# A change to a kernel

A Trainium2 kernel in raw Bass. Each change is traced through the code before it is run; then its result is given, and at the end why.

## The inputs

From the reference program:

~~~python
kernel_name = 'mk_conv_preact_d1_conv_nhwc16_r2_6c1e6b'
_drawn_inputs = setup_inputs
def setup_inputs(seed: int=0):
    np.random.seed(seed)
    _w = jnp.asarray
    def _rec_inputs():
        import jax
        import jax.numpy as jnp
        _gk = jax.random.key(seed)
        x = -0.0002928 + 1 * jax.random.normal(jax.random.fold_in(_gk, 1), (8, 256, 32, 16), jnp.float32)
        return x
    x = _rec_inputs()
    def _L0_conv_setup():
        import jax, jax.numpy as jnp
        import numpy as np
        B, S, C_IN, M = (8, 256, 32, 16)
        C_OUT, N_HEADS = (32, 8)
        C_H = C_OUT * N_HEADS
        def _mv_linear(x, W, b):
            return jnp.einsum('oc,bscm->bsom', W, x) + b[None, None, :, None]
        key = jax.random.key(seed)
        ks = jax.random.split(key, 9)
        scale = 0.02
        return {'x': jax.random.normal(ks[0], (B, S, C_IN, M), dtype=jnp.float32), 'Wq': jax.random.normal(ks[1], (C_H, C_IN), dtype=jnp.float32) * scale, 'bq': jnp.zeros((C_H,), dtype=jnp.float32), 'Wk': jax.random.normal(ks[2], (C_H, C_IN), dtype=jnp.float32) * scale, 'bk': jnp.zeros((C_H,), dtype=jnp.float32), 'Wv': jax.random.normal(ks[3], (C_H, C_IN), dtype=jnp.float32) * scale, 'bv': jnp.zeros((C_H,), dtype=jnp.float32), 'Wo': jax.random.normal(ks[4], (C_OUT, C_H), dtype=jnp.float32) * scale, 'bo': jnp.zeros((C_OUT,), dtype=jnp.float32)}
    _L0_conv_all = _L0_conv_setup()
    _L0_conv_in = {k: v for k, v in _L0_conv_all.items() if k in ('Wq', 'bq', 'Wk', 'bk', 'Wv', 'bv', 'Wo', 'bo')}
    del _L0_conv_all
    return {'x': x, 'L0_conv_Wq': _L0_conv_in['Wq'], 'L0_conv_bq': _L0_conv_in['bq'], 'L0_conv_Wk': _L0_conv_in['Wk'], 'L0_conv_bk': _L0_conv_in['bk'], 'L0_conv_Wv': _L0_conv_in['Wv'], 'L0_conv_bv': _L0_conv_in['bv'], 'L0_conv_Wo': _L0_conv_in['Wo'], 'L0_conv_bo': _L0_conv_in['bo']}
def setup_inputs(seed=0):
    import zlib
    import numpy as np
    out = dict(_drawn_inputs(seed))
    spreads = {'L0_conv_bq': (0.0, 0.388),
     'L0_conv_bk': (0.0, 0.338),
     'L0_conv_bv': (0.0, 0.1),
     'L0_conv_bo': (0.0, 0.1)}
    factors = {'L0_conv_Wq': 8.0, 'L0_conv_Wk': 3.111}
    for name, (base, spread) in spreads.items():
        noise = np.random.default_rng([zlib.crc32(name.encode()), seed]).standard_normal(out[name].shape)
        drawn = base * np.exp(spread * noise) if base else spread * noise
        out[name] = jnp.asarray(drawn.astype(out[name].dtype))
    for name, factor in factors.items():
        out[name] = (out[name] * factor).astype(out[name].dtype)
    return out
~~~

## The kernel

This version passes the check below. Parts that the changes do not touch are left out, as marked.

~~~python
import numpy as np
from contextlib import ExitStack
import concourse.bass as bass
from concourse import mybir
B, S, C, M = 8, 256, 32, 16
CH = 256
G = 8
P = 128
Q = P // C
T = M // Q
SC = S // P
HC = CH // P
PER_GROUP = S * C * (M // G)
EPS = 1e-5
NP = 3
ST = NP * (C + 1)
DIAG = 0
# ... lines 18 to 49 stand in the diff
            return j
    return None
def shape_constants():
# ... lines 53 to 56 left out
    for hf in range(2):
        rows = (p // C) % 2 == hf
        k[rows, MEAN + hf * P:MEAN + (hf + 1) * P] = -1.0 / (PER_GROUP * C)
# ... lines 60 to 66 stand in the diff
    k[p, PAIR + p // (2 * C)] = 1.0
    return k
# ... lines 69 to 74 left out
def build(nc, x_rows, x_cols, wq_stack, wk_rep, bk_rep, wv, wo, bv, bo_rep, consts, later, y_cols):
    f32 = mybir.dt.float32
    f32r = mybir.dt.float32r
    ALU = mybir.AluOpType
# ... lines 79 to 85 stand in the diff
    with ctx:
        def sb(name, shape, dt=f32):
            return ctx.enter_context(nc.sbuf_tensor(name, shape, dt))
        def bank(name):
            return ctx.enter_context(nc.psum_tensor(name, [P, 512], f32))
        def sem(name):
            return ctx.enter_context(nc.semaphore(name))
        k_sb = sb("k_sb", [P, NCONST])
        k2_sb = sb("k2_sb", [P, NLATER])
        wq_raw = sb("wq_raw", [ST, CH])
# ... lines 96 to 98 left out
        wk_sb = sb("wk_sb", [P, CH])
        bk_sb = sb("bk_sb", [P, CH])
        wv_sb = sb("wv_sb", [P, HC, C])
        wo_sb = sb("wo_sb", [P, HC, C])
        wobv = sb("wobv", [P, HC, C])
        bv_sb = sb("bv_sb", [P, HC])
# ... lines 105 to 110 stand in the diff
        xcT = sb("xcT", [P, 2, T, S])
# ... lines 112 to 114 left out
        nmT = sb("nmT", [P, B, T])
        gram = sb("gram", [P, T, C + 1])
# ... lines 117 to 121 left out
        gnorm = sb("gnorm", [P, 2, T, C])
        ssum = sb("ssum", [P, 2, T])
        sblk = sb("sblk", [P, 2, Q, T])
        t_sb = sb("t_sb", [P, 2, T + 1, CH])
# ... lines 126 to 128 left out
        rowsum = sb("rowsum", [P, NE // Q, Q, HC])
        e_sb = sb("e_sb", [P, NE, HC, CH])
        recip = sb("recip", [P, T, Q, HC, C])
        a_sb = sb("a_sb", [P, CH])
        aT = sb("aT", [P, HC, M])
        ws = sb("ws", [P, HC, T, Q, C])
        wn = sb("wn", [P, T, C])
        wf = sb("wf", [P, 2, T, C])
        beff = sb("beff", [P, 2, T])
        yb = sb("yb", [P, 2, T, S])
        s_bank = [bank(f"s_bank{i}") for i in range(NS)]
        acc = bank("acc")
        bx = bank("bx")
# ... lines 142 to 147 stand in the diff
        xT_loaded = [sem(f"xT_loaded{j}") for j in range(B)]
# ... lines 149 to 163 left out
        gram_done = sem("gram_done")
# ... lines 165 to 169 left out
        rs2_done = sem("rs2_done")
# ... lines 171 to 177 stand in the diff
        hi_done = sem("hi_done")
# ... lines 179 to 185 left out
        inverted = sem("inverted")
        summed = sem("summed")
        acc_read = sem("acc_read")
        a_mm = sem("a_mm")
        a_done = sem("a_done")
        ws_done = sem("ws_done")
        xcT_done = sem("xcT_done")
        w_mm = sem("w_mm")
# ... lines 194 to 217 stand in the diff
                          ).then_inc(stacked_first[g][q], 16)
        def low_first(eng, q, g):
            eng.dma_start(stack[2 * C:3 * C, 0, q, 2 * g:2 * g + 2, :].bitcast(f32),
                          t_parts[C * q:C * q + C, 0, 1, 2 * g:2 * g + 2, :].bitcast(f32)
                          ).then_inc(stacked_first[g][q], 16)
        def bias(eng, side, part):
            dst = stack[NP * C:NP * C + 2, side] if part == 0 else stack[NP * C + 2:ST, side]
            src = t_parts[0:2 * M, side, 0, T, :] if part == 0 else t_parts[0:M, side, 1, T, :]
            eng.dma_start(dst.bitcast(f32), src.bitcast(f32)).then_inc(bias_stacked[side], 16)
        diag_m = k_sb[:, DIAG:DIAG + C]
        same_m = k_sb[:, SAME:SAME + P]
# ... lines 229 to 235 stand in the diff
        def _(sp):
            def load_rows(j):
                sp.dma_start(xs[:, j], x_rows[j]).then_inc(xs_loaded[j], 16)
            def load_cols(j):
                sp.dma_start(xT[:, j], x_cols[j]).then_inc(xT_loaded[j], 16)
            def stack_up(j):
                side = j % 2
                after(sp, scores, M * (j - 1))
                sp.wait_ge(hi_done, j)
# ... lines 245 to 253 left out
                bias(sp, side, 0)
                sp.wait_ge(parts_done, j)
                bias(sp, side, 1)
# ... lines 257 to 266 stand in the diff
                sp.wait_ge(hi_first[g], 1)
                for q in range(Q):
                    high_first(sp, q, g)
            sp.wait_ge(lo_first[1], 1)
# ... lines 271 to 273 left out
            for b in range(B):
# ... lines 275 to 280 left out
                if b + 2 < B:
# ... lines 282 to 288 stand in the diff
            sp.wait_ge(y_stored[B % 2], 16 * (B // 2))
            sp.wait_ge(y_stored[(B - 1) % 2], 16 * (B // 2 + 1))
        @block.tensor
        def _(pe):
            def sum_rows(j):
                src = rows_of(pe, j)
                dst = stat_bank(j)
                if j >= 2:
                    pe.wait_ge(vare_done, 1 if j == 2 else j)
# ... lines 298 to 304 stand in the diff
            def mean(j):
                pe.wait_ge(part_done, j + 1)
                dst = stat_bank(j)
                for hf in range(2):
                    mm = nc.tensor.matmul(dst[:, 4 * hf:4 * hf + 4], k_sb[:, MEAN + P * hf:MEAN + P * hf + P],
                                          part[:, :], start=True, stop=True)
                mm.then_inc(mean_mm, 1)
            def gram_of(j):
                pe.wait_ge(mean_done, j + 1)
                if j < 2:
                    pe.wait_ge(centred_by_dve, j + 1)
                if j != 1:
                    pe.wait_ge(centred, max(j, 1))
                if j == 0:
                    pe.wait_ge(set_zeros, 2)
                after(pe, a_done, j - 3)
                dst = stat_bank(j)
                for t in range(T):
                    for ch in range(SC):
                        for q in range(Q):
                            mm = nc.tensor.matmul(dst[C * q:C * q + C, (C + 1) * t:(C + 1) * (t + 1)],
                                                  xc[:, ch, Q * t + q, 0:C], xc[:, ch, Q * t + q, :],
                                                  start=(ch == 0), stop=(ch == SC - 1))
                mm.then_inc(gram_mm, 1)
# ... lines 329 to 363 stand in the diff
                side = b % 2
# ... lines 365 to 373 left out
                for h in range(HC):
                    mm = nc.tensor.matmul(s_bank[p % NS][:, CH * h:CH * h + CH], wq_st[:, P * h:P * h + P],
                                          stack[:, side, p % Q, p // Q, :], start=True, stop=True)
                mm.then_inc(scores, 1)
            def column_sums(b, t, h):
                if h == 0:
                    pe.wait_ge(inverted, T * b + t + 1)
                    if t == 0:
                        after(pe, acc_read, b)
                    if b == 0 and t == 0:
# ... lines 384 to 395 stand in the diff
                pe.wait_ge(vare_done, min(j + 4, B))
                for h in range(HC):
                    mm = nc.tensor.matmul(bx[:, M * h:M * h + M], a_sb[:, P * h:P * h + P], pick_m,
                                          start=True, stop=True)
                mm.then_inc(a_mm, 1)
# ... lines 401 to 439 stand in the diff
                        rows = slice(C * q, C * q + C)
                        nc.tensor.matmul(dst[rows, 0:CH], src[rows, 0:C], src[rows, 0:CH], start=True, stop=True)
            def element(b):
                last = b == B - 1
                at = OUT_LAST if last else OUT_FIRST if b == 1 else OUT
# ... lines 445 to 486 stand in the diff
            keep_busy(s_bank[3], k_sb, 1)
            gram_of(0)
            mean(1)
# ... lines 490 to 504 stand in the diff
            score(0, 1)
            keep_busy(s_bank[3], wk_sb, 1)
            score(0, 2)
            keep_busy(s_bank[3], wk_sb, 1)
            for b in range(B):
                element(b)
            for h in range(HC):
                column_sums(B - 1, T - 1, h)
            keep_busy(s_bank[0], wk_sb, 1)
            a_columns(B - 1)
# ... lines 515 to 521 stand in the diff
                dve.wait_ge(part_mm, j + 1)
                after(dve, mean_mm, j)
                nc.vector.tensor_reduce(part[:, :], stat_bank(j)[:, 0:CH].rearrange("p (g e) -> p g e", g=G // 2),
                                        op=ALU.add, axis=AX.X).then_inc(part_done, 1)
            def read_mean(j):
# ... lines 527 to 533 left out
            def read_gram(j):
                dve.wait_ge(gram_mm, j + 1)
                after(dve, sblk_done, j)
                nc.vector.tensor_copy(gram[:, :, :].rearrange("p t c -> p (t c)"),
                                      stat_bank(j)[:, 0:T * (C + 1)]).then_inc(gram_done, 1)
            def sum_diagonal(j):
                dve.wait_ge(diag_done, j + 1)
                nc.vector.tensor_reduce(trace[:, :], gdiag[:, :, :], op=ALU.add, axis=AX.X).then_inc(trace_done, 1)
            def read_variance(j):
                dve.wait_ge(var_mm, j + 1)
                after(dve, rs_done, j)
                after(dve, ssum_done, j)
                if j == 0:
                    dve.wait_ge(k2_loaded, 16)
# ... lines 548 to 561 stand in the diff
                after(dve, parts_done, j - 2)
                nc.vector.scalar_tensor_tensor(t_sb[0:2 * M, j % 2, T, :], bk_sb[0:2 * M, :], rows_all[0:2 * M, :],
                                               by[0:2 * M, 0:CH], ALU.mult, ALU.add).then_inc(tb_done, 1)
            def high_part(j):
                dve.wait_ge(t_read, T * (j + 1))
                dve.wait_ge(tb_done, j + 1)
                nc.vector.tensor_copy(t_parts[:, j % 2, 0].rearrange("p t n -> p (t n)"),
                                      t_sb[:, j % 2].rearrange("p t n -> p (t n)")).then_inc(hi_done, 1)
            def maximum(b, p):
                dve.wait_ge(scores, M * b + p + 1)
                nc.vector.tensor_reduce(negmax[:, p % NS, :],
                                        s_bank[p % NS][:, :].rearrange("p (h n) -> p h n", h=HC),
# ... lines 574 to 580 stand in the diff
                nc.vector.tensor_copy(a_sb[:, :], acc[:, 0:CH]).then_inc(acc_read, 1)
            def read_a(j):
                dve.wait_ge(a_mm, j + 1)
                after(dve, w_mm, j)
                nc.vector.tensor_copy(aT[:, :, :].rearrange("p h m -> p (h m)"),
                                      bx[:, 0:HC * M]).then_inc(a_done, 1)
            def read_weights(j):
# ... lines 588 to 608 stand in the diff
                last = b == B - 1
                at = OUT_LAST if last else OUT_FIRST if b == 1 else OUT
                for p in range(M):
                    slot = M * b + p
                    if p + LEAD < M:
                        maximum(b, p + LEAD)
                    elif not last:
                        maximum(b + 1, p + LEAD - M)
# ... lines 617 to 650 stand in the diff
            def centre_first(j, parts):
                dve.wait_ge(mean_done, j + 1)
                after(dve, gram_mm, j)
                src = rows_of(dve, j)
                for ch, groups in parts:
                    shift = nm[:, 0:groups, None, None].to_broadcast([P, groups, M // G, C])
                    last = nc.vector.tensor_tensor(
                        xc[:, ch, :, 0:C].rearrange("p (g k) c -> p g k c", g=G)[:, 0:groups],
                        src[:, ch].rearrange("p (g k) c -> p g k c", g=G)[:, 0:groups], shift, ALU.add)
                last.then_inc(centred_by_dve, 1)
# ... lines 661 to 667 left out
            def scaled_first(j):
                dve.wait_ge(vare_done, j + 1)
                nc.vector.reciprocal(rs2[:, :], vare[:, 0:T]).then_inc(rs2_done, 1)
                dve.wait_ge(rs2_done, j + 1)
                nc.vector.tensor_tensor(gnorm[:, j], gram[:, :, 0:C], rs2[:, :, None].to_broadcast([P, T, C]),
                                        ALU.mult).then_inc(gnorm_done, 1)
            def split_first(g):
                dve.wait_ge(t_read, 2 * g + 2)
                rows = t_sb[:, 0, 2 * g:2 * g + 2, :]
                nc.vector.tensor_copy(t_parts[:, 0, 0, 2 * g:2 * g + 2, :], rows).then_inc(hi_first[g], 1)
                dve.wait_ge(hi_first[g], 1)
# ... lines 679 to 689 stand in the diff
            read_mean(1)
            read_variance(0)
# ... lines 692 to 697 stand in the diff
            split_first(0)
            diagonal_first(1)
            read_gram(1)
            sum_diagonal(1)
            sum_groups(2)
# ... lines 703 to 725 left out
            def add_identity_last(j):
                dve.wait_ge(wn_done, j + 1)
                nc.vector.tensor_tensor(wf[:, j % 2], wn[:, :, :], diag_m[:, None, :].to_broadcast([P, T, C]),
                                        ALU.add).then_inc(wf_done, 1)
# ... lines 730 to 736 left out
            read_odd(B - 1)
        @block.scalar
        def _(act):
            def exponentials(b, p):
# ... lines 741 to 774 stand in the diff
            nc.scalar.preload_act_table(ACT.Exp)
            act.wait_ge(bias_split, 1)
            bias(act, 0, 0)
# ... lines 778 to 780 left out
            bias(act, 0, 1)
            for q in range(1, Q):
# ... lines 783 to 789 stand in the diff
                pool.wait_ge(mean_done, j + 1)
                src = rows_of(pool, j)
                shift = nm[:, G // 2:G, None, None].to_broadcast([P, G // 2, M // G, C])
                nc.gpsimd.tensor_tensor(xc[:, 1, :, 0:C].rearrange("p (g k) c -> p g k c", g=G)[:, G // 2:G],
                                        src[:, 1].rearrange("p (g k) c -> p g k c", g=G)[:, G // 2:G], shift,
                                        ALU.add).then_inc(centred, 1)
            def centre_rows(j):
                pool.wait_ge(mean_done, j + 1)
                src = rows_of(pool, j)
# ... lines 799 to 805 left out
            def column_means(j):
                after(pool, mean_cols_done, j)
                nc.gpsimd.tensor_tensor(nm_own[:, :, :], nm[:, :].rearrange("p (t k) -> p t k", k=2),
                                        pair_m[:, None, :].to_broadcast([P, T, 2]), ALU.mult).then_inc(nm_own_done, 1)
# ... lines 810 to 812 left out
            def diagonal(j):
                pool.wait_ge(gram_done, j + 1)
# ... lines 815 to 821 left out
            def scaled_gram(j):
# ... lines 823 to 829 stand in the diff
                pool.wait_ge(rs_done, j + 1)
                after(pool, tb_mm, j)
                after(pool, t_read, T * (j - 1))
                nc.gpsimd.tensor_tensor(ssum[:, j % 2, 0::2], gram[:, 0::2, C], rs[:, j, 0::2], ALU.mult)
# ... lines 834 to 839 left out
            def high_part(j):
                pool.wait_ge(t_read, T * (j + 1))
                pool.wait_ge(tb_done, j + 1)
# ... lines 843 to 849 stand in the diff
                                        ALU.mult, ALU.add).then_inc(wq_split, 1)
                pool.wait_ge(wq_split, 2)
                nc.gpsimd.tensor_tensor(wq_st[:, :], wq_part[:, :], wq_raw[:, :], ALU.add).then_inc(wq_split, 1)
            def split_bias_first():
                pool.wait_ge(tb_done, 1)
                rows = t_sb[0:2 * M, 0, T, :]
                nc.gpsimd.tensor_copy(t_parts[0:2 * M, 0, 0, T, :], rows).then_inc(bias_split, 1)
# ... lines 857 to 859 left out
            def low_part(j):
                pool.wait_ge(hi_done, j)
                nc.gpsimd.tensor_tensor(t_parts[:, j % 2, 1], t_sb[:, j % 2], t_parts[:, j % 2, 0].bitcast(f32),
                                        ALU.subtract).then_inc(parts_done, 1)
# ... lines 864 to 870 stand in the diff
                pool.wait_ge(a_done, j + 1)
                after(pool, w_mm, j)
                nc.gpsimd.tensor_tensor(ws[:, :, :, :, :].rearrange("p h t q c -> p h (t q) c"),
                                        wo_sb[:, :, None, :].to_broadcast([P, HC, M, C]),
                                        aT[:, :, :, None].to_broadcast([P, HC, M, C]), ALU.mult
# ... lines 876 to 884 stand in the diff
            nc.gpsimd.memset(xc[:, :, :, C:C + 1], 1.0).then_inc(set_zeros, 1)
# ... lines 886 to 894 stand in the diff
            scaled_sums(1)
# ... lines 896 to 898 left out
            low_part(1)
# ... lines 900 to 905 stand in the diff
            def element(b):
# ... lines 907 to 931 left out
    x, wq, bq, wk, bk, wv, bv, wo, bo = (np.asarray(a) for a in (
        x, L0_conv_Wq, L0_conv_bq, L0_conv_Wk, L0_conv_bk, L0_conv_Wv, L0_conv_bv, L0_conv_Wo, L0_conv_bo))
# ... lines 934 to 942 left out
        "bo_rep": np.tile(bo, Q)[:, None],
# ... lines 944 to 956 left out
~~~

## The check

Each version is built for the chip and then run in the instruction-level simulator with its race detector on. The run must end, and the outputs must be finite and agree with the reference within bounds. A version can fail by a data race, a semaphore race, a deadlock, NaN or inf, wrong values, a read of memory that it has not written, or a refusal by the build. The simulator fills memory that was never written with NaN and refuses most reads of bytes that still belong to an earlier tile. The race detector takes semaphore waits and drains, with what follows from them, as order. Queue order serves between TensorE's matmuls and transposes, except in the row-tile case below; on another engine it does not order a compute instruction's write after an earlier compute instruction's read, whatever the distance. It also counts as data races, when nothing orders them, two engines on one PSUM bank and 32-partition quadrant, reads included; two matmuls from different row tiles of one tiling mode into one bank and quadrant; and two Pool instructions in which different Q7 cores both read or both write the same 16 partitions, the cores being counted from each operand's start partition. A wait on an engine's compute instruction covers its earlier compute instructions. Most reads of SBUF or PSUM bytes last written under another tensor's name are refused, padding included.

## Change 1, to the kernel above

~~~diff
--- before.py
+++ after.py
@@ -18,32 +18,33 @@
 SAME = DIAG + C
 MEAN = SAME + P
 PICK = MEAN + 2 * P
-ONES = PICK + M
-LOMASK = ONES + C
+LOMASK = PICK + M
 OWN = LOMASK + 1
 PAIR = OWN + Q
 NCONST = PAIR + 2
 SWAP = 0
 EPSILON = SWAP + P
 NLATER = EPSILON + T + 2
-ANCHOR = {2: 7, 3: 22, 4: 36, **{j: M * (j - 2) + 3 for j in range(5, B)}}
+ANCHOR = {2: 8, 3: 22, 4: 36, **{j: M * (j - 2) + 4 for j in range(5, B)}}
 CHAIN = dict(
-    sum_rows=-19, mean=-16, gram=-11, variance=-6, t_product=0, tb_product=5,
-    sum_groups=-18, read_mean=-15, read_gram=-9, sum_diagonal=-8, read_variance=-5,
-    read_t0=1, read_t1=2, read_t2=3, read_t3=4, read_tb=6,
+    sum_rows=-19, mean=-16, gram=-12, variance=-6, t01_product=0, t23_product=1, tb_product=5,
+    sum_groups=-17, read_mean=-15, read_gram=-10, sum_diagonal=-8, read_variance=-5,
+    read_t1=2, read_t3=3, read_t0=4, read_t2=5, read_tb=7,
 )
 EARLY = {
-    2: {**CHAIN, **dict(gram=-7, variance=-4, read_gram=-6, sum_diagonal=-5, read_variance=-3)},
-    3: {**CHAIN, **dict(sum_rows=-17, mean=-14, gram=-10, sum_groups=-16, read_mean=-13)},
-    4: {**CHAIN, **dict(sum_rows=-18, mean=-15, sum_groups=-17, read_mean=-14)},
+    2: {**CHAIN, **dict(gram=-8, read_gram=-7, sum_diagonal=-6, variance=-5, read_variance=-4)},
+    3: {**CHAIN, **dict(sum_rows=-17, mean=-14, gram=-10, sum_groups=-16, read_mean=-13, read_gram=-9)},
+    4: {**CHAIN, **dict(sum_rows=-18)},
 }
-OUT = dict(read_acc=3, a_columns=5, read_a=6, weights=13, read_weights=15,
-           y_product=11, read_even=12, read_odd=12)
-OUT_FIRST = {**OUT, **dict(a_columns=7, read_a=8)}
-OUT_LAST = dict(read_acc=3, a_columns=4, read_a=5, weights=8, read_weights=10,
-                y_product=1, read_even=2, read_odd=3,
-                y_second=12, read_even_second=13, read_odd_second=13)
-BUSY = {(1, 3): 1, (1, 5): 1, (B - 1, 1): 2, (B - 1, 5): 2, (B - 1, 6): 1, (B - 1, 9): 1}
+OUT = dict(read_acc=4, a_columns=5, read_a=6, weights=12, read_weights=13,
+           y01_product=13, read_y0=14)
+OUT_NEXT = dict(y23_product=0, read_y2=1, read_odd=2)
+OUT_FIRST = {**OUT, **dict(a_columns=6, read_a=7)}
+OUT_LAST = dict(read_acc=4, a_columns=5, read_a=6, weights=9, read_weights=10,
+                y01_product=4, y23_product=5, read_y0=5, read_y2=6, read_odd=7,
+                y01_second=12, y23_second=13, read_y0_second=13, read_y2_second=14, read_odd_second=14)
+BUSY = {(0, 1): 1, (0, 2): 1, (0, 3): 1, (0, 5): 1, (1, 3): 1, (1, 5): 1,
+        (B - 1, 3): 1, (B - 1, 8): 1, (B - 1, 9): 1, (B - 1, 11): 1}
 def due(step, slot):
     for j, anchor in ANCHOR.items():
         if slot == anchor + EARLY.get(j, CHAIN)[step]:
@@ -60,7 +61,6 @@
     for m in range(M):
         t, q = m // Q, m % Q
         k[C * (q ^ (t % 2)) + t, PICK + m] = 1.0
-    k[:, ONES:ONES + C] = 1.0
     k[1:2 * C:2, LOMASK] = -1.0
     k[NP * C + 1, LOMASK] = -1.0
     k[p, OWN + p // C] = 1.0
@@ -79,7 +79,7 @@
     ACT = mybir.ActivationFunctionType
     AX = mybir.AxisListType
     NS = 4
-    NE = 2 * Q
+    NE = 3 * Q
     LEAD = 2
     AHEAD = 3
     ctx = ExitStack()
@@ -105,6 +105,7 @@
         bo_sb = sb("bo_sb", [P, 1])
         rows_all = sb("rows_all", [P, 1])
         half = sb("half", [P, T])
+        ones = sb("ones", [P, C])
         xs = sb("xs", [P, B, SC, M, C])
         xT = sb("xT", [P, B, T, S])
         xc = sb("xc", [P, SC, M, C + 1])
@@ -142,6 +143,9 @@
         by = bank("by")
         bz = bank("bz")
         k_loaded = sem("k_loaded")
+        wk_loaded = sem("wk_loaded")
+        bk_loaded = sem("bk_loaded")
+        wq_loaded = sem("wq_loaded")
         k2_loaded = sem("k2_loaded")
         w_loaded = sem("w_loaded")
         xs_loaded = [sem(f"xs_loaded{j}") for j in range(B)]
@@ -171,7 +175,8 @@
         gnorm_done = sem("gnorm_done")
         ssum_done = sem("ssum_done")
         sblk_done = sem("sblk_done")
-        t_mm = sem("t_mm")
+        t01_mm = sem("t01_mm")
+        t23_mm = sem("t23_mm")
         tb_mm = sem("tb_mm")
         t_read = sem("t_read")
         tb_done = sem("tb_done")
@@ -194,24 +199,29 @@
         wn_done = sem("wn_done")
         wf_done = sem("wf_done")
         beff_done = sem("beff_done")
-        y_mm = sem("y_mm")
-        even_read = sem("even_read")
+        y01_mm = sem("y01_mm")
+        y23_mm = sem("y23_mm")
+        y0_read = sem("y0_read")
+        y2_read = sem("y2_read")
         odd_read = sem("odd_read")
         y_stored = [sem(f"y_stored{side}") for side in range(2)]
         def after(eng, s, count):
             if count > 0:
                 eng.wait_ge(s, count)
         def rows_of(eng, j):
-            eng.wait_ge(xs_loaded[j], 16)
+            eng.wait_ge(xs_loaded[j], 32 if j == 0 else 16)
             return xs[:, j]
         def stat_bank(j):
             return acc if j == 1 else bx
         def across(q):
             return slice(C * (q ^ 1), C * (q ^ 1) + C)
-        def odd_t_bank(j):
-            return {0: s_bank[0], 1: acc}.get(j, by)
-        def odd_y_bank(j):
-            return bx if j == B - 1 else by
+        def t_bank(j, t):
+            if j == 0:
+                return (bz, s_bank[0], s_bank[1], s_bank[2])[t]
+            return bz if t % 2 == 0 else acc if j == 1 else by
+        def t_cols(j, t):
+            i = 0 if j == 0 else t // 2
+            return slice(CH * i, CH * i + CH)
         def high_first(eng, q, g):
             part = t_parts[C * q:C * q + C, 0, 0, None, 2 * g:2 * g + 2, :].to_broadcast([C, 2, 2, CH])
             eng.dma_start(stack[0:2 * C, 0, q, 2 * g:2 * g + 2, :].bitcast(f32), part.bitcast(f32)
@@ -229,7 +239,6 @@
         pick_m = k_sb[:, PICK:PICK + M]
         own_m = k_sb[:, OWN:OWN + Q]
         pair_m = k_sb[:, PAIR:PAIR + 2]
-        ones_m = k_sb[:, ONES:ONES + C]
         swap_m = k2_sb[:, SWAP:SWAP + P]
         block = ctx.enter_context(nc.Block())
         @block.sync
@@ -257,10 +266,13 @@
                 for q in range(Q):
                     low(q)
             def store(j):
-                sp.wait_ge(even_read, j + 1)
+                sp.wait_ge(y0_read, j + 1)
+                sp.wait_ge(y2_read, j + 1)
                 sp.wait_ge(odd_read, j + 1)
                 sp.dma_start(y_cols[j], yb[:, j % 2]).then_inc(y_stored[j % 2], 16)
-            for j in range(4):
+            sp.dma_start(xs[:, 0, 0], x_rows[0, :, 0]).then_inc(xs_loaded[0], 16)
+            sp.dma_start(k_sb[:, :], consts).then_inc(k_loaded, 16)
+            for j in range(1, 4):
                 load_rows(j)
             load_cols(0)
             for g in range(2):
@@ -282,7 +294,7 @@
                     stack_up(b + 2)
             store(B - 3)
             store(B - 2)
-            for h, done in ((1, odd_read), (0, even_read)):
+            for h, done in ((1, odd_read), (0, y2_read)):
                 sp.wait_ge(done, B)
                 sp.dma_start(y_cols[B - 1, :, h::2, :], yb[:, (B - 1) % 2, h::2, :]
                              ).then_inc(y_stored[(B - 1) % 2], 16)
@@ -298,7 +310,7 @@
                 for ch in range(SC):
                     for hf in range(2):
                         k = 2 * ch + hf
-                        mm = nc.tensor.matmul(dst[C * k:C * k + C, 0:CH], ones_m,
+                        mm = nc.tensor.matmul(dst[C * k:C * k + C, 0:CH], ones[:, :],
                                               src[:, ch, 8 * hf:8 * hf + 8, :].rearrange("p m c -> p (m c)"),
                                               start=True, stop=True)
                 mm.then_inc(part_mm, 1)
@@ -329,35 +341,33 @@
             def variance(j):
                 pe.wait_ge(gram_done, j + 1)
                 pe.wait_ge(trace_done, j + 1)
+                after(pe, beff_done, j - 3)
                 if j == 0:
                     pe.wait_ge(k2_loaded, 16)
                 nc.tensor.matmul(stat_bank(j)[:, 0:T], same_m, trace[:, :], start=True, stop=True)
                 nc.tensor.matmul(stat_bank(j)[:, T:T + 2], swap_m, gram[:, 1::2, C], start=True, stop=True
                                  ).then_inc(var_mm, 1)
-            def t_product(j):
+            def t_product(j, first, done):
                 pe.wait_ge(gnorm_done, j + 1)
                 after(pe, t_read, T * j)
                 after(pe, tb_done, j)
-                after(pe, beff_done, j - 3)
-                after(pe, even_read, j - 4)
+                after(pe, y2_read, j - 4)
                 after(pe, odd_read, j - 4)
-                odd = odd_t_bank(j)
-                if odd is acc:
+                if j == 1:
                     pe.wait_ge(vare_done, 2)
-                for i in range(2):
-                    cols = slice(CH * i, CH * i + CH)
-                    for q in range(Q):
-                        rows = slice(C * q, C * q + C)
-                        nc.tensor.matmul(bz[rows, cols], gnorm[rows, j % 2, 2 * i, :], wk_sb[rows, :],
-                                         start=True, stop=True)
-                        mm = nc.tensor.matmul(odd[across(q), cols], gnorm[rows, j % 2, 2 * i + 1, :], wk_sb[rows, :],
-                                              start=True, stop=True)
-                mm.then_inc(t_mm, 1)
+                even, odd, cols = t_bank(j, first), t_bank(j, first + 1), t_cols(j, first)
+                for q in range(Q):
+                    rows = slice(C * q, C * q + C)
+                    nc.tensor.matmul(even[rows, cols], gnorm[rows, j % 2, first, :], wk_sb[rows, :],
+                                     start=True, stop=True)
+                    mm = nc.tensor.matmul(odd[across(q), cols], gnorm[rows, j % 2, first + 1, :], wk_sb[rows, :],
+                                          start=True, stop=True)
+                mm.then_inc(done, 1)
             def tb_product(j):
                 pe.wait_ge(sblk_done, j + 1)
                 after(pe, tb_done, j)
                 if j >= 2:
-                    pe.wait_ge(t_read, T * (j + 1))
+                    pe.wait_ge(t_read, T * j + 2)
                 nc.tensor.matmul(by[0:2 * M, 0:CH], sblk[:, :, :, :].rearrange("p k q t -> p (k q t)"), wk_sb[:, :],
                                  start=True, stop=True).then_inc(tb_mm, 1)
             def score(b, p):
@@ -384,12 +394,13 @@
                         pe.wait_ge(t_read, 2 * T)
                 for q in range(Q):
                     mm = nc.tensor.matmul(acc[C * q:C * q + C, 0:CH], recip[:, t, q, h, :],
-                                          e_sb[:, (Q * t + q) % NE, h, :],
+                                          e_sb[:, (M * b + Q * t + q) % NE, h, :],
                                           start=(t == 0 and h == 0), stop=(t == T - 1 and h == HC - 1))
                 if h == HC - 1:
                     mm.then_inc(summed, 1)
             def a_columns(j):
                 if j == 0:
+                    pe.wait_ge(w_loaded, 16 * 4)
                     pe.wait_ge(set_pool, 1)
                 pe.wait_ge(acc_read, j + 1)
                 pe.wait_ge(mean_done, min(j + 5, B))
@@ -401,39 +412,35 @@
             def weights(j):
                 pe.wait_ge(ws_done, j + 1)
                 pe.wait_ge(a_done, j + 1)
-                pe.wait_ge(tb_done, min(j + 4, B))
-                after(pe, odd_read, j)
+                pe.wait_ge(gram_done, min(j + 5, B))
                 for h in range(HC):
                     for q in range(Q):
-                        nc.tensor.matmul(by[C * q:C * q + C, 0:T * C], wv_sb[:, h, :], ws[:, h, :, q, :],
+                        nc.tensor.matmul(bx[C * q:C * q + C, 0:T * C], wv_sb[:, h, :], ws[:, h, :, q, :],
                                          start=(h == 0), stop=(h == HC - 1))
                 for h in range(HC):
                     for q in range(Q):
                         step = Q + 1 if q % 2 == 0 else Q - 1
                         a_q = aT[:, h, :].rearrange("p (u v) -> p u v", v=2 * Q)[:, :, q:q + step + 1:step]
-                        mm = nc.tensor.matmul(by[C * q:C * q + C, P:P + T], wobv[:, h, :], a_q,
+                        mm = nc.tensor.matmul(bx[C * q:C * q + C, P:P + T], wobv[:, h, :], a_q,
                                               start=(h == 0), stop=(h == HC - 1))
                 mm.then_inc(w_mm, 1)
-            def y_product(j):
+            def y_product(j, first, done):
                 pe.wait_ge(wf_done, j + 1)
                 pe.wait_ge(xcT_done, j + 1)
                 pe.wait_ge(t_read, T * min(j + 5, B))
                 pe.wait_ge(tb_done, min(j + 5, B))
-                pe.wait_ge(beff_done, j + 1)
-                after(pe, even_read, j)
+                after(pe, y2_read, j)
                 after(pe, odd_read, j)
-                odd = odd_y_bank(j)
-                if odd is bx:
-                    pe.wait_ge(a_done, B)
-                for i in range(2):
-                    cols = slice(S * i, S * i + S)
-                    for q in range(Q):
-                        rows = slice(C * q, C * q + C)
-                        nc.tensor.matmul(bz[rows, cols], wf[rows, j % 2, 2 * i, :], xcT[rows, j % 2, 2 * i, :],
-                                         start=True, stop=True)
-                        mm = nc.tensor.matmul(odd[across(q), cols], wf[rows, j % 2, 2 * i + 1, :],
-                                              xcT[rows, j % 2, 2 * i + 1, :], start=True, stop=True)
-                mm.then_inc(y_mm, 1)
+                if first == 2:
+                    pe.wait_ge(y0_read, j + 1)
+                cols = slice(S * (first // 2), S * (first // 2) + S)
+                for q in range(Q):
+                    rows = slice(C * q, C * q + C)
+                    nc.tensor.matmul(bz[rows, cols], wf[rows, j % 2, first, :], xcT[rows, j % 2, first, :],
+                                     start=True, stop=True)
+                    mm = nc.tensor.matmul(by[across(q), cols], wf[rows, j % 2, first + 1, :],
+                                          xcT[rows, j % 2, first + 1, :], start=True, stop=True)
+                mm.then_inc(done, 1)
             def keep_busy(dst, src, count):
                 for _ in range(count):
                     for q in range(Q):
@@ -445,42 +452,55 @@
                 for p in range(M):
                     slot = M * b + p
                     if (b, p) in BUSY:
-                        if last:
-                            pe.wait_ge(even_read, B - 2 if p > at["y_product"] else B - 3)
+                        if b == 0:
+                            keep_busy(acc, wk_sb, BUSY[b, p])
                         else:
-                            pe.wait_ge(t_read, T * (b + 2))
-                        keep_busy(bz, wk_sb, BUSY[b, p])
+                            if last:
+                                pe.wait_ge(y2_read, B - 2 if p > at["y01_product"] else B - 3)
+                            else:
+                                pe.wait_ge(t_read, T * (b + 2))
+                            keep_busy(bz, wk_sb, BUSY[b, p])
                     if p + AHEAD < M:
                         score(b, p + AHEAD)
                     elif not last:
                         score(b + 1, p + AHEAD - M)
+                    if b >= 3 and p == OUT_NEXT["y23_product"]:
+                        y_product(b - 3, 2, y23_mm)
                     if (j := due("sum_rows", slot)) is not None:
                         sum_rows(j)
-                    if slot >= Q + 1 and p % Q in (1, 2):
-                        n = (slot - Q - 1) // Q
-                        column_sums(n // T, n % T, p % Q - 1)
+                    if slot >= Q + 2 and p % Q in (2, 3):
+                        n = (slot - Q - 2) // Q
+                        column_sums(n // T, n % T, p % Q - 2)
+                    if (j := due("mean", slot)) is not None:
+                        mean(j)
+                    if last and p == at["y01_product"]:
+                        y_product(b - 2, 0, y01_mm)
+                    if last and p == at["y23_product"]:
+                        y_product(b - 2, 2, y23_mm)
+                    if (j := due("t01_product", slot)) is not None:
+                        t_product(j, 0, t01_mm)
+                    if (j := due("t23_product", slot)) is not None:
+                        t_product(j, 2, t23_mm)
                     if b >= 1 and p == at["a_columns"]:
                         a_columns(b - 1)
-                    if (j := due("mean", slot)) is not None:
-                        mean(j)
-                    if (j := due("t_product", slot)) is not None:
-                        t_product(j)
+                    if (j := due("gram", slot)) is not None:
+                        gram_of(j)
                     if (j := due("tb_product", slot)) is not None:
                         tb_product(j)
-                    if (j := due("gram", slot)) is not None:
-                        gram_of(j)
                     if b >= 1 and p == at["weights"]:
                         weights(b - 1)
-                    if b >= 2 and p == at["y_product"]:
-                        y_product(b - 2)
-                    if last and p == at["y_second"]:
-                        y_product(b - 1)
                     if (j := due("variance", slot)) is not None:
                         variance(j)
+                    if 2 <= b < B - 1 and p == at["y01_product"]:
+                        y_product(b - 2, 0, y01_mm)
+                    if last and p == at["y01_second"]:
+                        y_product(b - 1, 0, y01_mm)
+                    if last and p == at["y23_second"]:
+                        y_product(b - 1, 2, y23_mm)
             pe.wait_ge(set_zeros, 1)
-            keep_busy(s_bank[3], t_sb[:, 0, T, :], 4)
+            keep_busy(s_bank[3], t_sb[:, 0, T, :], 3)
+            sum_rows(0)
             pe.wait_ge(k_loaded, 16)
-            sum_rows(0)
             keep_busy(s_bank[3], k_sb, 1)
             mean(0)
             sum_rows(1)
@@ -490,15 +510,18 @@
             keep_busy(s_bank[3], k_sb, 1)
             variance(0)
             sum_rows(2)
-            pe.wait_ge(w_loaded, 16 * 7)
-            t_product(0)
+            pe.wait_ge(wk_loaded, 16)
+            t_product(0, 0, t01_mm)
+            keep_busy(s_bank[3], wk_sb, 1)
             tb_product(0)
             gram_of(1)
-            keep_busy(s_bank[3], wk_sb, 2)
+            t_product(0, 2, t23_mm)
+            keep_busy(s_bank[3], wk_sb, 3)
             variance(1)
             mean(2)
-            keep_busy(s_bank[3], wk_sb, 1)
-            t_product(1)
+            keep_busy(s_bank[3], wk_sb, 2)
+            t_product(1, 0, t01_mm)
+            t_product(1, 2, t23_mm)
             tb_product(1)
             score(0, 0)
             keep_busy(s_bank[3], wk_sb, 1)
@@ -515,7 +538,8 @@
             keep_busy(s_bank[0], wk_sb, 4)
             weights(B - 1)
             keep_busy(s_bank[0], wk_sb, 2)
-            y_product(B - 1)
+            y_product(B - 1, 0, y01_mm)
+            y_product(B - 1, 2, y23_mm)
         @block.vector
         def _(dve):
             def sum_groups(j):
@@ -548,14 +572,13 @@
                 nc.vector.tensor_tensor(vare[:, :], stat_bank(j)[:, 0:T + 2], k2_sb[:, EPSILON:EPSILON + T + 2], ALU.add
                                         ).then_inc(vare_done, 1)
             def read_t(j, t):
-                dve.wait_ge(t_mm, j + 1)
+                dve.wait_ge(t01_mm if j == 0 and t < 2 else t23_mm, j + 1)
                 dve.wait_ge(ssum_done, j + 1)
                 after(dve, parts_done, j - 2)
                 if j == 2:
                     dve.wait_ge(lo_first[1], 1)
-                src = bz if t % 2 == 0 else odd_t_bank(j)
                 mm = nc.vector.scalar_tensor_tensor(t_sb[:, j % 2, t, :], bk_sb[:, :], ssum[:, j % 2, t:t + 1],
-                                                    src[:, CH * (t // 2):CH * (t // 2) + CH], ALU.mult, ALU.add)
+                                                    t_bank(j, t)[:, t_cols(j, t)], ALU.mult, ALU.add)
                 mm.then_inc(t_read, 1)
             def read_tb(j):
                 dve.wait_ge(tb_mm, j + 1)
@@ -574,7 +597,7 @@
                                         op=ALU.max, axis=AX.X, negate=True).then_inc(maxed, 1)
             def invert(b, t):
                 dve.wait_ge(exped, M * b + Q * (t + 1))
-                nc.vector.reciprocal(recip[:, t, :, :, t], rowsum[:, t % 2, :, :]).then_inc(inverted, 1)
+                nc.vector.reciprocal(recip[:, t, :, :, t], rowsum[:, (T * b + t) % (NE // Q), :, :]).then_inc(inverted, 1)
             def read_acc(j):
                 dve.wait_ge(summed, T * (j + 1))
                 after(dve, a_mm, j)
@@ -588,21 +611,21 @@
                 dve.wait_ge(w_mm, j + 1)
                 dve.wait_ge(rs_done, j + 1)
                 after(dve, wf_done, j)
-                nc.vector.tensor_tensor(wn[:, :, :], by[:, 0:T * C].rearrange("p (t c) -> p t c", t=T),
+                nc.vector.tensor_tensor(wn[:, :, :], bx[:, 0:T * C].rearrange("p (t c) -> p t c", t=T),
                                         rs[:, j, :, None].to_broadcast([P, T, C]), ALU.mult).then_inc(wn_done, 1)
             def read_bias(j):
                 dve.wait_ge(w_mm, j + 1)
                 dve.wait_ge(mean_cols_done, j + 1)
-                after(dve, even_read, j - 1)
+                after(dve, y2_read, j - 1)
                 after(dve, odd_read, j - 1)
-                nc.vector.scalar_tensor_tensor(beff[:, j % 2, :], by[:, P:P + T], bo_sb[:, :], nmT[:, j, :],
+                nc.vector.scalar_tensor_tensor(beff[:, j % 2, :], bx[:, P:P + T], bo_sb[:, :], nmT[:, j, :],
                                                ALU.add, ALU.subtract).then_inc(beff_done, 1)
             def read_odd(j):
-                dve.wait_ge(y_mm, j + 1)
+                dve.wait_ge(y23_mm, j + 1)
                 dve.wait_ge(beff_done, j + 1)
                 after(dve, y_stored[j % 2], 16 * (j // 2))
                 nc.vector.tensor_tensor(yb[:, j % 2, 1::2, :],
-                                        odd_y_bank(j)[:, :].rearrange("p (i s) -> p i s", i=2),
+                                        by[:, :].rearrange("p (i s) -> p i s", i=2),
                                         beff[:, j % 2, 1::2, None].to_broadcast([P, 2, S]), ALU.add
                                         ).then_inc(odd_read, 1)
             def element(b):
@@ -617,34 +640,31 @@
                     if slot >= Q + 1 and p % Q == 1:
                         n = (slot - Q - 1) // Q
                         invert(n // T, n % T)
+                    if b >= 3 and p == OUT_NEXT["read_odd"]:
+                        read_odd(b - 3)
                     if (j := due("sum_groups", slot)) is not None:
                         sum_groups(j)
                     if b >= 1 and p == at["read_acc"]:
                         read_acc(b - 1)
-                    if (j := due("read_t0", slot)) is not None:
-                        read_t(j, 0)
                     if (j := due("read_mean", slot)) is not None:
                         read_mean(j)
-                    if (j := due("read_t1", slot)) is not None:
-                        read_t(j, 1)
                     if b >= 1 and p == at["read_a"]:
                         read_a(b - 1)
-                    if (j := due("read_t2", slot)) is not None:
-                        read_t(j, 2)
-                    if (j := due("read_t3", slot)) is not None:
-                        read_t(j, 3)
+                    for t in (1, 3, 0, 2):
+                        if (j := due(f"read_t{t}", slot)) is not None:
+                            read_t(j, t)
+                    if (j := due("read_gram", slot)) is not None:
+                        read_gram(j)
                     if (j := due("read_tb", slot)) is not None:
                         read_tb(j)
-                    if (j := due("read_gram", slot)) is not None:
-                        read_gram(j)
                     if (j := due("sum_diagonal", slot)) is not None:
                         sum_diagonal(j)
-                    if (j := due("read_variance", slot)) is not None:
-                        read_variance(j)
                     if b >= 1 and p == at["read_weights"]:
                         read_weights(b - 1)
                         read_bias(b - 1)
-                    if b >= 2 and p == at["read_odd"]:
+                    if (j := due("read_variance", slot)) is not None:
+                        read_variance(j)
+                    if last and p == at["read_odd"]:
                         read_odd(b - 2)
                     if last and p == at["read_odd_second"]:
                         read_odd(b - 1)
@@ -679,11 +699,11 @@
                 nc.vector.tensor_tensor(t_parts[:, 0, 1, 2 * g:2 * g + 2, :], rows,
                                         t_parts[:, 0, 0, 2 * g:2 * g + 2, :].bitcast(f32), ALU.subtract
                                         ).then_inc(lo_first[g], 1)
-            dve.wait_ge(k_loaded, 16)
             sum_groups(0)
             read_mean(0)
             centre_first(0, ((0, G), (1, G // 2)))
             sum_groups(1)
+            dve.wait_ge(k_loaded, 16)
             diagonal_first(0)
             read_gram(0)
             sum_diagonal(0)
@@ -692,6 +712,7 @@
             scaled_first(0)
             centre_first(1, ((0, G), (1, G)))
             dve.wait_ge(set_zeros, 3)
+            dve.wait_ge(bk_loaded, 16)
             read_t(0, 0)
             read_t(0, 1)
             read_tb(0)
@@ -741,34 +762,39 @@
                 n = M * b + p
                 act.wait_ge(maxed, n + 1)
                 if p % Q == 0:
-                    after(act, summed, T * b + p // Q - 1)
+                    after(act, summed, T * b + p // Q - NE // Q + 1)
                 for h in range(HC):
-                    last = nc.scalar.activation(e_sb[:, p % NE, h, :], s_bank[p % NS][:, CH * h:CH * h + CH],
+                    last = nc.scalar.activation(e_sb[:, n % NE, h, :], s_bank[p % NS][:, CH * h:CH * h + CH],
                                                 ACT.Exp, bias=negmax[:, p % NS, h:h + 1],
-                                                accum_out=rowsum[:, p // Q % 2, p % Q, h:h + 1])
+                                                accum_out=rowsum[:, n // Q % (NE // Q), p % Q, h:h + 1])
                 last.then_inc(exped, 1)
-            def read_even(j):
-                act.wait_ge(y_mm, j + 1)
+            def read_even(j, t):
+                act.wait_ge(y01_mm if t == 0 else y23_mm, j + 1)
                 act.wait_ge(beff_done, j + 1)
                 after(act, y_stored[j % 2], 16 * (j // 2))
-                for i in range(2):
-                    last = nc.scalar.activation(yb[:, j % 2, 2 * i, :], bz[:, S * i:S * i + S], ACT.Identity,
-                                                bias=beff[:, j % 2, 2 * i:2 * i + 1])
-                last.then_inc(even_read, 1)
+                nc.scalar.activation(yb[:, j % 2, t, :], bz[:, S * (t // 2):S * (t // 2) + S], ACT.Identity,
+                                     bias=beff[:, j % 2, t:t + 1]).then_inc(y0_read if t == 0 else y2_read, 1)
             def element(b):
                 last = b == B - 1
                 at = OUT_LAST if last else OUT_FIRST if b == 1 else OUT
                 for p in range(M):
                     exponentials(b, p)
-                    if b >= 2 and p == at["read_even"]:
-                        read_even(b - 2)
-                    if last and p == at["read_even_second"]:
-                        read_even(b - 1)
-            act.dma_start(k_sb[:, :], consts).then_inc(k_loaded, 16)
-            act.dma_start(wk_sb[:, :], wk_rep).then_inc(w_loaded, 16)
+                    if b >= 3 and p == OUT_NEXT["read_y2"]:
+                        read_even(b - 3, 2)
+                    if b >= 2 and p == at["read_y0"]:
+                        read_even(b - 2, 0)
+                    if last and p == at["read_y2"]:
+                        read_even(b - 2, 2)
+                    if last and p == at["read_y0_second"]:
+                        read_even(b - 1, 0)
+                    if last and p == at["read_y2_second"]:
+                        read_even(b - 1, 2)
+            act.dma_start(xs[:, 0, 1], x_rows[0, :, 1]).then_inc(xs_loaded[0], 16)
+            act.dma_start(wk_sb[:, :], wk_rep).then_inc(wk_loaded, 16)
+            act.dma_start(wq_raw[:, :], wq_stack).then_inc(wq_loaded, 16)
             act.dma_start(k2_sb[:, :], later).then_inc(k2_loaded, 16)
-            for dst, src in ((bk_sb, bk_rep), (wq_raw, wq_stack),
-                             (bv_sb, bv), (bo_sb, bo_rep)):
+            act.dma_start(bk_sb[:, :], bk_rep).then_inc(bk_loaded, 16)
+            for dst, src in ((bv_sb, bv), (bo_sb, bo_rep)):
                 act.dma_start(dst[:, :], src).then_inc(w_loaded, 16)
             for dst, src in ((wo_sb, wo), (wv_sb, wv)):
                 act.dma_start(dst[:, :, :], src.rearrange("(h p) c -> p h c", p=P)).then_inc(w_loaded, 16)
@@ -783,7 +809,8 @@
                 low_first(act, q, 0)
             for b in range(B):
                 element(b)
-            read_even(B - 1)
+            read_even(B - 1, 0)
+            read_even(B - 1, 2)
         @block.gpsimd
         def _(pool):
             def centre_rest(j):
@@ -823,7 +850,7 @@
                 pool.wait_ge(rs_done, j + 1)
                 nc.gpsimd.tensor_tensor(rs2[:, :], rs[:, j, :], rs[:, j, :], ALU.mult).then_inc(rs2_done, 1)
                 pool.wait_ge(rs2_done, j + 1)
-                after(pool, t_mm, j - 1)
+                after(pool, t23_mm, j - 1)
                 nc.gpsimd.tensor_tensor(gnorm[:, j % 2], gram[:, :, 0:C],
                                         rs2[:, :, None].to_broadcast([P, T, C]), ALU.mult).then_inc(gnorm_done, 1)
             def scaled_sums(j):
@@ -843,7 +870,8 @@
                 nc.gpsimd.tensor_copy(t_parts[:, j % 2, 0].rearrange("p t n -> p (t n)"),
                                       t_sb[:, j % 2].rearrange("p t n -> p (t n)")).then_inc(hi_done, 1)
             def split_wq():
-                pool.wait_ge(w_loaded, 16 * 7)
+                pool.wait_ge(k_loaded, 16)
+                pool.wait_ge(wq_loaded, 16)
                 nc.gpsimd.tensor_copy(wq_hi[:, :], wq_raw[:, :]).then_inc(wq_split, 1)
                 pool.wait_ge(wq_split, 1)
                 nc.gpsimd.tensor_scalar(wq_part[:, :], wq_hi[:, :].bitcast(f32), k_sb[0:ST, LOMASK:LOMASK + 1], 0.0,
@@ -864,7 +892,7 @@
             def centre_cols(j):
                 pool.wait_ge(xT_loaded[j], 16)
                 pool.wait_ge(mean_cols_done, j + 1)
-                after(pool, y_mm, j - 1)
+                after(pool, y23_mm, j - 1)
                 nc.gpsimd.tensor_tensor(xcT[:, j % 2], xT[:, j], nmT[:, j, :, None].to_broadcast([P, T, S]), ALU.add
                                         ).then_inc(xcT_done, 1)
             def scale_wo(j):
@@ -876,9 +904,10 @@
                                         ).then_inc(ws_done, 1)
             def add_identity(j):
                 pool.wait_ge(wn_done, j + 1)
-                after(pool, y_mm, j - 1)
+                after(pool, y23_mm, j - 1)
                 nc.gpsimd.tensor_tensor(wf[:, j % 2], wn[:, :, :], diag_m[:, None, :].to_broadcast([P, T, C]),
                                         ALU.add).then_inc(wf_done, 1)
+            nc.gpsimd.memset(ones[:, :], 1.0)
             nc.gpsimd.memset(half[:, :], -0.5)
             nc.gpsimd.memset(rows_all[:, :], float(S))
             nc.gpsimd.memset(t_sb[:, :, T, :], 0.0).then_inc(set_zeros, 1)
@@ -886,9 +915,9 @@
             nc.gpsimd.memset(recip[:, :, :, :, :], 0.0).then_inc(set_zeros, 1)
             centre_rest(0)
             column_means(0)
+            split_wq()
             power(0)
             scaled_sums(0)
-            split_wq()
             split_bias_first()
             column_means(1)
             power(1)
@@ -900,6 +929,7 @@
             power(2)
             scaled_gram(2)
             scaled_sums(2)
+            pool.wait_ge(w_loaded, 16 * 4)
             for h in range(HC):
                 last = nc.gpsimd.tensor_scalar(wobv[:, h], wo_sb[:, h, :], bv_sb[:, h:h + 1], 0.0, ALU.mult, ALU.add)
             last.then_inc(set_pool, 1)
~~~

### Trace

1. Hunks in order.
- Constants: ONES leaves k_sb; ANCHOR, CHAIN, EARLY, OUT*, BUSY get new slots; OUT_NEXT is new; BUSY gains b = 0 entries.
- NE 8 to 12 (e_sb, rowsum). New `ones` [P, C].
- Semaphores wk_loaded, bk_loaded, wq_loaded; t_mm and y_mm split in two; even_read becomes y0_read and y2_read.
- rows_of(0) waits for 32; t_bank/t_cols place T(0) in bz, s_bank[0..2].
- SP and ACT split the load of xs[:, 0]; store waits change.
- PE: sum_rows uses `ones`; variance waits on beff_done; t_product and y_product run in halves; weights move from by to bx; element order and fillers change.
- DVE: read_t, invert, read_weights, read_bias, read_odd and element order.
- ACT: exponentials ring, read_even per t, load order.
- Pool: split_wq moved, waits renamed, memset of `ones`.

2. `ones`: who writes it before sum_rows(0)? Pool runs `memset(ones)` ahead of `memset(t_sb[:, :, T, :], 0.0).then_inc(set_zeros, 1)`, and PE starts with `wait_ge(set_zeros, 1)`. A wait on an engine's compute instruction covers its earlier compute instructions, so the read is ordered.

3. k_sb before it is loaded? PE waits for k_loaded ahead of keep_busy and mean(0). DVE's sum_groups(0) reads PSUM only, and read_mean(0) needs mean_mm. Pool's column_means(0) reads pair_m after centre_rest(0) waited for mean_done 1, which follows PE's k_loaded wait. split_wq waits for k_loaded and wq_loaded itself.

4. Weight loads. w_loaded now counts bv, bo, wo, wv: 4 × 16. PE waits for 64 in a_columns(0), Pool before wobv, and DVE's bo_sb read follows w_mm. wk is guarded by wk_loaded and bk by bk_loaded. xs[:, 0] gets two increments of 16 and rows_of waits for 32, the full count.

5. Ring of 12. Group g = 4b + p//4 overwrites group g − 3 and waits for summed ≥ g − 2, exactly groups 0..g − 3. For b = 0, p = 12: g = 3, summed 1. Writer index n % 12 equals reader index `(M * b + Q * t + q) % NE`; rowsum index n//4 % 3 equals (4b + t) % 3. recip[:, t] was last read by group g − 4, below g − 3, and invert waits for exped, so the chain reaches it. Growth is 8 KiB in e_sb; the main printed sizes leave far more than 5 KiB, with about 196 KB of a usable 208 KiB.

6. bx now carries weights. Middle trip b = 3: sum_rows(6) slot 49 (p 1), mean p 4, a_columns(2) p 5 waits for mean_done 7, gram(6) p 8 waits for a_done 3, weights(2) p 12 waits for gram_done 7, variance(6) p 14 waits for beff_done 3, and read_variance is p 15. Each reader of bx finishes before the next writer. In b = 5..7, with no chain left, a_columns(j) waits for acc_read j + 1, which on DVE follows read_bias(j − 1). All these matmuls use full rows, so row tiles do not clash there.

7. y in halves, bz and by. y01(0) at b = 2 p 13 needs t_read 20 and tb_done 5; the chain for j = 4 ends at slot 43 = p 11. y23(0) at b = 3 p 0 waits for y0_read 1, issued by ACT at b = 2 p 14. t_product(5) at b = 3 p 4 waits for y2_read 1 and odd_read 1. Last batch: y01(5) p 4, y23(5) p 5 waits for y0_read 6 from ACT p 5, whose exponential needs score 5, issued at PE p 2. y01(6) p 12 and y23(6) p 13 behave alike. No cycle appears. Pool's own element order is left out.

8. tb_product(j ≥ 2) waits for only T·j + 2 t_reads. DVE now reads t in order 1, 3, 0, 2, so the first two increments are exactly the odd ones that read `by`. The shortened count holds.

9. T(0) in s_bank[0..2]: score(0, 0..2) overwrites these. PE's t_product(1) waits `after(pe, t_read, T * j)` = 4, so all T(0) reads precede the scores.

10. The b = 0 fillers: `if b == 0: keep_busy(acc, wk_sb, BUSY[b, p])` at p = 1, 2, 3, 5. What does acc hold then? t_bank(1, 1) and t_bank(1, 3) return acc. t_product(1, 0) writes acc columns 0:256 and t_product(1, 2) columns 256:512; DVE's read_t(1, 1) and read_t(1, 3) must read them. keep_busy writes `dst[rows, 0:CH]` in all four quadrants: the same bank, and T(1)'s t = 1 bytes.

11. Which waits lie on PE between t_product(1, 2) and the filler at (0, 1)? tb_product(1): sblk_done 2 and tb_done 1, since its t_read wait applies only for j ≥ 2. tb_done 1 is read_tb(0), ahead of T(1). Then score(0, 0..3); s_banks are fresh for these, and their stack data is group 0, released by hi_first[0] and lo_first[0], which follow only t_read 2. gram_of(2) at slot 0 waits for mean_done 3 and centred 2, which concern mean(2), issued before t_product(1). None of the printed ones names t_read 8.

12. Could the existing guard serve? `pe.wait_ge(t_read, 2 * T)` stands in column_sums for b = 0, t = 0, first run at slot 6. The fillers at slots 1, 2, 3 and 5 precede it. The other branch, `pe.wait_ge(t_read, T * (b + 2))`, would be 8 at b = 0, but b == 0 skips it. For p ≥ 2 a wait on exped through score(0, 4) could reach DVE's later maxima; (0, 1) precedes score(0, 4). Some waits of score (lines 365-373) and the DVE order around read_t(1) are left out, so an unseen wait is possible.

13. A second conflict sits at the same place. t_product(1) sends row tile q to quadrant q ^ 1 of acc; keep_busy sends row tile q to quadrant q. That puts two different row tiles into one bank and quadrant. The Trainium skill says on PSUM that such writes are left to software to synchronise; no printed semaphore separates them either.

14. Weighing. Loads, ring, bx order, y halves and by counts close on printed waits. The unclosed access is keep_busy(acc) at (0, 1): PE writes a bank whose T(1) data DVE has yet to read, ahead of the wait that used to be the first guard on acc. It would be met early, as a PSUM race rather than as wrong values. The forecast is a data race, with the hidden score waits as the remaining chance of a pass.

Verdict before the run: it fails with a data race (chance of passing: 36 in 100).

### Result

The version failed with a data race.

~~~text
PsumBankConflict: PSUM bank conflict (core 0): PE WRITE(acc) and the earlier DVE READ(acc) both use PSUM bank 4, partitions 0-31, and nothing orders them: the earlier instruction is DVE instruction #38 and engine PE is only synchronized with DVE instructions through #29.
Prior Instruction I-2405 : DVE TensorScalarPtr wait:S[ssum_done]>=2 out=[dt.float32@t_sb_set+2048:[[2560, 128], [1, 256]]] in=[dt.float32@bk_sb_set:[[256, 128], [1, 256]], dt.float32@ssum_set+7:[[8, 128], [1, 1]], dt.float32@acc_set+256:[[512, 128], [1, 256]]] op0=AluOpType.mult reverse0=False op1=AluOpType.add reverse1=False apply_transpose=False is_tensor_scalar_addr=False is_scalar_tensor_tensor=True is_tensor_tensor_scan=False negate_second_output=False  update:S[t_read]++1
Current Instruction I-475 :  PE Matmult out=[dt.float32@acc_set:[[512, 32], [1, 256]]] in=[dt.float32@wk_sb_set:[[256, 32], [1, 256]], dt.float32@wk_sb_set:[[256, 32], [1, 32]]] start_tensor_calc=True stop_tensor_calc=True tile_size=(32, 32) tile_position=(0, 0) 
~~~

## Trying a fix

Steps 10 to 12 found this fault. The message's current PE instruction is the filler into `acc`; DVE #38, reading from `acc` column 256, is `read_t(1, 3)`. PE is synchronized with DVE only through #29. The filler branch for `b == 0` must supply `t_read` 8.

~~~diff
--- before.py
+++ after.py
@@ -454,4 +454,5 @@
                     if (b, p) in BUSY:
                         if b == 0:
+                            pe.wait_ge(t_read, T * (b + 2))
                             keep_busy(acc, wk_sb, BUSY[b, p])
                         else:
~~~

`t_read` 8 follows both T(1) reads of `acc`, and they follow `t_product(1)`, so the row-tile pair of step 13 is ordered too. No `due` slot exists for j = 1, so those reads likely stand in DVE's left-out prologue and need only products and scores already issued; a deadlock is unlikely. The fillers end at slot 5, before the first column sums at slot 6. A hidden Pool order or a second race remains the main risk. Chance of passing: 86 in 100.

The patched version passed the check.

The pass confirms that a wait for all eight T(1) and T(0) reads ahead of the b = 0 fillers cures the fault, and that it brings no deadlock in the simulator; the patched version was not run on a chip. The fillers stay in `acc`. The new wait also stands ahead of `score(0, 4)`; whether the waits of that score already placed it after those reads cannot be told, since they are left out. That the reads stand in DVE's prologue was a guess at left-out lines. No other place needs mending in the printed code.

## Why change 1 failed

The PSUM page of the Trainium skill gives the rule: two engines on one bank and quadrant at once collide, reads get wrong data and the chip raises an error. Before the change there were no b = 0 fillers, so the wait in `column_sums` came first. A filler ahead of `read_t(1, 1)` would also overwrite columns 0:256, T(1)'s t = 1 values (not run). A run on the chip could give wrong results too.

The trace in hindsight. Steps 10 to 12 decided it; the count holds: fillers at slots 1, 2, 3 and 5, guard at slot 6, `T * (b + 2)` skipped at b = 0.

False: step 6, "In b = 5..7, with no chain left": `t01_product` of j = 7 is at slot 84, `t23_product` at 85 and `tb_product` at 89, all in b = 5. None touches bx, so its conclusion on bx stands.

Step 12 left open an unseen score wait; the message shows that none covers the last read of T(1). Step 5's "about 196 KB" rests partly on left-out lines. Step 13's row-tile clash between `t_product(1, 2, t23_mm)` and the filler in acc was not reported. In the patched version the fillers stay in acc, and the wait on the T(1) reads, which follow `t23_mm`, orders that pair too.

To carry over. When filler matmuls are added to a PSUM bank at earlier slots, find that bank's last reader and check that a wait that covers it precedes the first filler, not merely the next real use of the bank.
